# A change to a kernel

A Trainium2 kernel in raw Bass. Each change is traced through the code before it is run; then its result is given, and at the end why.

## The inputs

The reference program's inputs, by name, type and shape:

~~~text
L0_attn_x: float16 [4, 512, 512]
L0_attn_Wq: float16 [512, 512]
L0_attn_Wk: float16 [512, 128]
L0_attn_Wv: float16 [512, 128]
L0_attn_Wo: float16 [512, 512]
L0_ffn_SU_ug: float32 [512]
L0_ffn_SU_dp: float32 [2048]
L0_ffn_Wscale_ug: float32 [4096]
L0_ffn_Wscale_dp: float32 [512]
L0_ffn_W_up: float32 [2048, 512]
L0_ffn_W_gate: float32 [2048, 512]
L0_ffn_W_down: float32 [512, 2048]
L1_attn_Wq: float32 [384, 512]
L1_attn_Wk: float32 [384, 512]
L1_attn_Wv: float32 [384, 512]
L1_attn_Wo: float32 [512, 384]
L1_attn_Wb: float32 [6, 512]
L1_attn_Wa: float32 [6, 512]
L1_attn_Wg: float32 [384, 512]
L1_attn_conv_q: float32 [384, 4]
L1_attn_conv_k: float32 [384, 4]
L1_attn_conv_v: float32 [384, 4]
L1_attn_o_norm_w: float32 [64]
L1_attn_A_log: float32 [6]
L1_attn_dt_bias: float32 [6]
L1_ffn_up_weight: float32 [2048, 512]
L1_ffn_down_weight: float32 [512, 2048]
L1_ffn_up_scale: float32 [2048]
L1_ffn_down_scale: float32 [512]
L1_ffn_output_scale: float32 [1]
~~~

## The kernel

This version passes the check below. Parts that the changes do not touch are left out, as marked.

~~~python
import concourse.bass as bass
from concourse import mybir
from contextlib import ExitStack
F32 = mybir.dt.float32
F16 = mybir.dt.float16
I32 = mybir.dt.int32
ALU = mybir.AluOpType
ACT = mybir.ActivationFunctionType
AX = mybir.AxisListType
P = 128
B, T, D = 4, 512, 512
KT = D // P
TT = T // P
NT = B * TT
NH, NKV = 32, 8
G = NH // NKV
DH = D // NH
VW = 2 * DH
SC = G * TT
INTER = 2048
FT = INTER // P
UG = 2 * FT
NCH = UG // 4
RAISE = 16.0
NU = B * NKV
STEPS = SC // 2
BSTEPS = NKV * STEPS
LAG = 9
SLOTS = 4
OT = KT + 1
FFN_STEP = 32
DOWN_END = (8, 16, 24, 32)
# ... lines 33 to 43 stand in the diff
        b, m = t // BSTEPS, t % BSTEPS
        if t % STEPS == 0 and 0 < t <= NU * STEPS:
            order.append(("mT", t // STEPS - 1))
        if t % 16 == Q_STEP and t // 16 + 1 < NU // 2:
            order.append(("q", t // 16 + 1))
        if m == V_STEP and b + 1 < B:
            order.append(("v", b + 1))
        if m == K_STEP and b + 1 < B:
            order.append(("k", b + 1))
        if b and m in OUT_STEP:
            order.append(("wo", (b - 1) * TT + OUT_STEP.index(m)))
    return {k: n for n, k in enumerate(order)}
def layer0(nc, d, x1_dram):
    ctx = ExitStack()
    with ctx:
        def sb(name, shape, dt):
            return ctx.enter_context(nc.sbuf_tensor(name, shape, dt))
        def sem(name):
            return ctx.enter_context(nc.semaphore(name))
        bank = [ctx.enter_context(nc.psum_tensor(f"bank{i}", [P, 512], F32)) for i in range(8)]
        SA, SB, OB, GB, MISC = bank[0:2], bank[2:4], bank[4], bank[5:7], bank[7]
        ident = sb("ident", [P, P], F16)
# ... lines 66 to 71 stand in the diff
        wo = sb("wo", [P, KT, D], F16)
        ug_hi = sb("ug_hi", [P, KT, 2 * INTER], F16)
        ug_lo = sb("ug_lo", [P, KT, 2 * INTER], F16)
        dn = sb("dn", [P, FT, D], F32)
        su_raw = sb("su_raw", [P, KT], F32)
        sud = sb("sud", [P, FT], F32)
        sudn = sb("sudn", [P, FT], F32)
        wsc = sb("wsc", [P, UG], F32)
        wsd = sb("wsd", [P, D], F32)
        amax = sb("amax", [P, 1 + NCH], F32)
        amaxa = sb("amaxa", [P, 1 + NCH], F32)
        powr = sb("powr", [P, 1 + NCH], F32)
        invp = sb("invp", [P, 1 + NCH], F32)
        sun = sb("sun", [P, KT], F32)
        suc = sb("suc", [P, 2, KT], F32)
        usc = sb("usc", [P, UG], F32)
        gsc = sb("gsc", [P, FT], F32)
        hsc = sb("hsc", [P, FT], F32)
        xnT = sb("xnT", [P, KT, B * T], F16)
        st = sb("st", [P, NT, 6], F32)
        mv = sb("mv", [P, NT, 2], F32)
        sd = sb("sd", [P, NT], F32)
# ... lines 94 to 102 stand in the diff
        kst = sb("kst", [P, T], F16)
        qB = sb("qB", [P, 2, T], F16)
        mS = sb("mS", [P, 2, TT, P], F16)
        probs = sb("probs", [P, 2 * G, T], F16)
# ... lines 107 to 109 left out
        otok = sb("otok", [P, SC, 32], F16)
        oT = sb("oT", [P, OT, T], F16)
        tg = sb("tg", [P, T], F32)
        fd = sb("fd", [P, 2, D], F32)
# ... lines 114 to 157 stand in the diff
                sp.wait_ge(S["mb_took"], MB["k", b] + 1)
                if u < SLOTS:
                    sp.wait_ge(S["slots_set"], 2)
                else:
                    sp.wait_ge(S["sb_ps"], (u - SLOTS + 1) * SC)
                for j in range(G):
                    r = 64 * (u % 2) + DH * j
                    sp.dma_start(qs[32 * j:32 * j + DH, slot, :], qst[r:r + DH, u // 2 % 2, :]).then_inc(S[f"heads_in{slot}"], 16)
# ... lines 166 to 173 stand in the diff
                    tt = OUT_STEP.index(m)
                    n = b * TT + tt
                    if n >= 2:
# ... lines 177 to 181 left out
                    sp.wait_ge(S["x1_ready"], n + 1)
                    sp.dma_start(x1_dram[b, tt], x1[:, tt % 2, :]).then_inc(S[f"x1_out{tt % 2}"], 16)
            sp.wait_ge(S["x1_out0"], 16 * NT // 2)
# ... lines 185 to 213 stand in the diff
                v.tensor_scalar(amaxa[:, c:c + 1], amaxa[:, c:c + 1], 1e-30, None, ALU.max).then_inc(S["pow_a"], 1)
                v.wait_ge(S["pow_a"], 3 * c + 1)
                v.tensor_scalar(powr[:, c:c + 1].bitcast(I32), amaxa[:, c:c + 1].bitcast(I32), 0x7F800000, None,
                                ALU.bitwise_and).then_inc(S["pow_a"], 1)
                v.wait_ge(S["pow_a"], 3 * c + 2)
                v.reciprocal(invp[:, c:c + 1], powr[:, c:c + 1]).then_inc(S["pow_a"], 1)
                v.wait_ge(S["pow_a"], 3 * c + 3)
            v.tensor_reduce(amax[:, 0:1], su_raw[:, :], AX.X, ALU.max,
                            apply_absolute_value=True).then_inc(S["amax_ready"], 1)
            power_of_two(0)
# ... lines 224 to 286 stand in the diff
                qt, j = divmod(i, G)
                v.tensor_reduce(mS[:, u % 2, qt, 32 * j + DH:32 * j + DH + 1], SA[n % 2][:, :], AX.X,
                                ALU.max).then_inc(S["max_done"], 1)
            def q_aug(u):
                v.wait_ge(S["mb_full"], MB["mT", u] + 1)
                v.wait_ge(S[f"heads_in{u % SLOTS}"], 128 * (u // SLOTS + 1))
                if u >= 2:
                    v.wait_ge(S["sb_ps"], (u - 1) * SC)
                v.tensor_tensor(qB[:, u % 2, :], qs[:, u % SLOTS, :], MISC[:, :].bitcast(F16)[:, 0:T],
# ... lines 296 to 305 stand in the diff
                                       ALU.mult, ALU.mult).then_inc(S["gb_took"], 1)
            def to_tokens(u):
                v.wait_ge(S["pv_done"], (u + 1) * TT)
# ... lines 309 to 311 left out
            def divide(u):
                g = u % NKV
                v.wait_ge(S["o_free"], u + 1)
                v.reciprocal(rl[:, :].rearrange("p (c d) -> p c d", d=1), oblk[:, :, DH:DH + 1]).then_inc(S["rl_ready"], 1)
# ... lines 316 to 321 left out
            def to_features(u):
                pair = u // 2
                v.wait_ge(S["o_done"], u + 1)
                if pair >= OT:
# ... lines 326 to 333 stand in the diff
            def second_gate(n):
                v.wait_ge(S["th_ready"], n + 1)
                v.scalar_tensor_tensor(th[:, n % 2, :], th[:, n % 2, :], 1.0, fd[:, n % 2, :],
                                       ALU.add, ALU.mult).then_inc(S["g2_done"], 1)
            def gated(n):
                v.wait_ge(S["g2_done"], n + 1)
                v.wait_ge(S["mb_full"], MB["wo", n] + 1)
                v.scalar_tensor_tensor(fd[:, n % 2, :], MISC[:, :], 0.5, th[:, n % 2, :],
                                       ALU.mult, ALU.mult).then_inc(S["mb_took"], 1)
            def residual(n):
                v.wait_ge(S["mb_took"], MB["wo", n] + 1)
# ... lines 345 to 357 stand in the diff
                    up_mul((t - 2) // BSTEPS, ((t - 2) % BSTEPS - FFN_STEP) // 2)
                if t % STEPS == 0 and 0 < t <= NU * STEPS:
                    q_aug(t // STEPS - 1)
                if t % STEPS == 2 and 0 <= t // STEPS - 2 < NU:
# ... lines 362 to 370 left out
                if b and m - 1 in OUT_STEP:
                    gated((b - 1) * TT + OUT_STEP.index(m - 1))
                if b and m - 2 in OUT_STEP:
# ... lines 374 to 405 stand in the diff
                    for slot in range(SLOTS):
                        a.wait_ge(S[f"heads_in{slot}"], 128 * (b * NKV // SLOTS))
                a.activation(kst[:, :], MISC[:, :], ACT.Copy).then_inc(S["mb_took"], 1)
            def evict_q(i):
                a.wait_ge(S["mb_full"], MB["q", i] + 1)
# ... lines 411 to 413 left out
                a.activation(qst[:, i % 2, :], MISC[:, :], ACT.Copy).then_inc(S["mb_took"], 1)
            def evict_v(b):
                a.wait_ge(S["mb_full"], MB["v", b] + 1)
                if b >= 2:
                    a.wait_ge(S["pv_done"], (b - 1) * NKV * TT)
                a.activation(vaug[:, b % 2, :, :, 0:DH], MISC[:, :].rearrange("p (t g c) -> p t g c", t=TT, g=NKV),
                             ACT.Copy).then_inc(S["mb_took"], 1)
            def exps(n):
                a.wait_ge(S["sb_ps"], n + 1)
                if n >= 2 * G:
                    a.wait_ge(S["pv_done"], n // G - 1)
# ... lines 425 to 449 stand in the diff
                if t % 16 == Q_STEP + 1 and t // 16 + 1 < NU // 2:
                    evict_q(t // 16 + 1)
                if m == V_STEP + 1 and b + 1 < B:
                    evict_v(b + 1)
                if m == K_STEP + 1 and b + 1 < B:
                    evict_k(b + 1)
                if b and m - 1 in DOWN_END:
# ... lines 457 to 491 stand in the diff
                pe.wait_ge(S["mb_took"], MB["q", i])
                b, tile = divmod(i, KT)
                for kt in range(KT):
                    mm = pe.matmul(MISC[:, :], wq[:, kt, tile * P:(tile + 1) * P], xnb(b, kt), start=kt == 0, stop=kt == KT - 1)
                mm.then_inc(S["mb_full"], 1)
            def project_k(b):
                if b:
                    pe.wait_ge(S["mb_took"], MB["k", b])
# ... lines 500 to 502 left out
            def project_v(b):
                pe.wait_ge(S["mb_took"], MB["v", b])
                for tt in range(TT):
                    for kt in range(KT):
                        mm = pe.matmul(MISC[:, tt * P:(tt + 1) * P], xnT[:, kt, b * T + tt * P:b * T + (tt + 1) * P],
                                       wv[:, kt, :], start=kt == 0, stop=kt == KT - 1)
                mm.then_inc(S["mb_full"], 1)
            def project_o(n):
# ... lines 511 to 516 stand in the diff
                mm.then_inc(S["mb_full"], 1)
            def turn_maxima(u):
                pe.wait_ge(S["mb_took"], MB["mT", u])
                pe.wait_ge(S["max_done"], (u + 1) * SC)
                bk = MISC[:, :].bitcast(F16)
                for qt in range(TT):
                    mm = pe.transpose(bk[:, qt * P:(qt + 1) * P], mS[:, u % 2, qt, :], ident[:, :])
                mm.then_inc(S["mb_full"], 1)
            def score_a(n):
                u, i = divmod(n, SC)
                qt, j = divmod(i, G)
                pe.matmul(SA[n % 2][:, :], qs[32 * j:32 * j + 32, u % SLOTS, qt * P:(qt + 1) * P],
                          ks[32 * j:32 * j + 32, u % SLOTS, :], start=True, stop=True).then_inc(S["sa_ps"], 1)
# ... lines 530 to 534 left out
            def four_scores(t):
# ... lines 536 to 539 left out
                if second and (t - LAG) % STEPS == 0:
                    pe.wait_ge(S["mb_took"], MB["mT", (t - LAG) // STEPS] + 1)
# ... lines 542 to 551 left out
            def weigh(w):
# ... lines 553 to 557 left out
                if kt == 0 and g == 0:
                    pe.wait_ge(S["mb_took"], MB["v", b] + 1)
                for j in range(G):
                    mm = pe.matmul(OB[32 * j:32 * j + 32, :], vaug[:, b % 2, kt, g, :], probs[:, (G * w + j) % (2 * G), :],
# ... lines 562 to 571 stand in the diff
                mm = pe.matmul(GB[n % 2][:, :], w[:, kt, col:col + P], xnb(b, kt), start=r == 0, stop=r == 2 * KT - 1)
# ... lines 573 to 594 stand in the diff
                    if b < B and m >= FFN_STEP:
                        for r in range(KT * half, KT * half + KT):
                            ffn_mm(b, m - FFN_STEP, r)
                    if half == 0 and t % STEPS == 0 and 0 < t <= NU * STEPS:
                        turn_maxima(t // STEPS - 1)
                if t % 16 == Q_STEP and t // 16 + 1 < NU // 2:
                    project_q(t // 16 + 1)
                if m == V_STEP and b + 1 < B:
                    project_v(b + 1)
                if m == K_STEP and b + 1 < B:
                    project_k(b + 1)
# ... lines 606 to 617 left out
LEVELS = (4, 5, 6)
SYS = LH * NB
ORDER = (3, 4, 5, 0, 1, 2, 6, 7, 8)
# ... lines 621 to 625 left out
HT = 2048 // P
# ... lines 627 to 632 left out
        for tt in range(TT):
# ... lines 634 to 637 left out
        for tt in range(TT + 1):
# ... lines 639 to 655 left out
def layer1(nc, d, x1_dram, lt_dram, s_dram, t_dram, out_dram):
    VI, AI = bank_order()
    ctx = ExitStack()
    with ctx:
        def sb(name, shape, dt=F32):
            return ctx.enter_context(nc.sbuf_tensor(name, shape, dt))
        def sem(name):
            return ctx.enter_context(nc.semaphore(name))
# ... lines 664 to 668 left out
        ident, upto, after, ones = (cmat[:, i, :] for i in range(4))
# ... lines 670 to 676 left out
        up = sb("up", [P, KT, 2048], F16)
        down = sb("down", [P, HT, D], F16)
# ... lines 679 to 694 left out
        st = sb("l1_st", [P, TT, 6])
        mv = sb("l1_mv", [P, TT, 2])
        rs0 = sb("rs0", [P, TT])
        rs = sb("l1_rs", [P, TT])
# ... lines 699 to 716 left out
        def quadrants(i):
            half = big[:, i].rearrange("p h c -> p (h c)")
# ... lines 719 to 729 left out
        fd, th, sqf, ba = ca, ct, yT[:, 0, :], yT[0:2 * LH, 1, :]
# ... lines 731 to 757 left out
        S = {n: sem("l1_" + n) for n in sum(OWN.values(), []) + [
            "const", "w_in0", "w_in1", "wo_in", "up_in0", "up_in1", "dn_in0", "dn_in1",
            "turns", "m_h", "m_r", "m_a", "m_p", "un_r", "w1h_r", "w1l_r", "up_r", "down_r",
            "pads", "usn_r", "dsc_r", "negA_r", "onw_r"]}
# ... lines 762 to 772 left out
        def _(sp):
            def load_x(n):
                sp.dma_start(xb, x1_dram[n].rearrange("t p n -> p t n")).then_inc(S["xb_in"], 16)
            load_x(0)
            for i in range(2):
                sp.dma_start(wst[:, 2 * i:2 * i + 2], d["w1"][:, 2 * i:2 * i + 2]).then_inc(S[f"w_in{i}"], 16)
# ... lines 779 to 786 left out
            sp.dma_start(dnst[0], d["downw"][:, 0:HT // 2]).then_inc(S["dn_in0"], 16)
            sp.wait_ge(S["up_r"], 1)
            sp.dma_start(dnst[1], d["downw"][:, HT // 2:]).then_inc(S["dn_in1"], 16)
            sp.dma_start(wo1[:, :, :], d["wo1"]).then_inc(S["wo_in"], 16)
            for b in range(B):
# ... lines 792 to 810 left out
                for par in range(2):
                    sp.dma_start(ssol[par * SYS:(par + 1) * SYS],
                                 s_dram.rearrange("(s q h) (b i) -> q (h b) s i", s=2, q=2, i=BS)[par]).then_inc(S["s_in"], 16)
# ... lines 814 to 837 left out
            sp.wait_ge(S["out0"], 16 * B * TT // 2)
            sp.wait_ge(S["out1"], 16 * B * TT // 2)
        @block.gpsimd
        def _(pool):
# ... lines 842 to 844 left out
            def rsqrt_var(n):
                pool.wait_ge(S["rs0_r"], n + 1)
                pool.tensor_tensor(rs[:, :], rs0[:, :], expo[:, 0:TT], ALU.pow).then_inc(S["rs_r"], 1)
# ... lines 848 to 858 left out
            def hidden(b, ht):
# ... lines 860 to 863 left out
                pool.tensor_tensor(hid[:, 1, ht, :], r32s[ht % 2][:, :], hid[:, 0, ht, :], ALU.subtract).then_inc(S["hid_r"], 1)
# ... lines 865 to 926 left out
        def _(v):
# ... lines 928 to 981 left out
            for b in range(B):
# ... lines 983 to 987 left out
                def conv(m):
                    n = b * NM + m
                    v.wait_ge(S["a_took"], AI[b, "pre", m] + 1)
                    src, c, cm = pre[:, m % 2, :], cas[m % 3], ORDER[m]
# ... lines 992 to 1164 left out
                    v.scalar_tensor_tensor(fd[:, :], take("wo", tt)[:, :], 0.5, th[:, :], ALU.mult, ALU.mult).then_inc(S["v_took"], 1)
# ... lines 1166 to 1169 left out
        def _(a):
            def turn_x(n, kts):
                for kt in kts:
                    a.wait_ge(S["a_full"], AI[n, "xT", kt] + 1)
                    a.activation(xT[:, kt, :, :].rearrange("p a b -> p (a b)"), abank[AI[n, "xT", kt] % 3][:, :].bitcast(F16), ACT.Copy).then_inc(S["a_took"], 1)
# ... lines 1175 to 1298 left out
        def _(pe):
            pe.wait_ge(S["const"], 16 * 12)
            def turn_x(n, kts):
                for kt in kts:
                    past(pe, "a_took", AI[n, "xT", kt] - 2)
                    pe.wait_ge(S["xl_r"], (n + 1) * TT)
                    bk = abank[AI[n, "xT", kt] % 3][:, :].bitcast(F16)
                    for i, t in enumerate((xh, xl)):
                        for tt in range(TT):
                            mm = pe.transpose(bk[:, i * T + tt * P:i * T + (tt + 1) * P], t[:, tt, kt * P:(kt + 1) * P], ident16[:, :])
                    mm.then_inc(S["a_full"], 1)
            turn_x(0, range(KT))
            for b in range(B):
# ... lines 1312 to 1395 left out
                for tt in range(TT):
# ... lines 1397 to 1410 left out
                    if tt == 1:
                        bk = afill("sT")
                        pe.wait_ge(S["small_r"], b * 5 + 3)
                        pe.transpose(bk[0:TT * LH, 0:P], sn.rearrange("p t h -> p (t h)"), ident).then_inc(S["a_full"], 1)
# ... lines 1415 to 1427 left out
                for tt in range(TT + 1):
# ... lines 1429 to 1433 left out
                    def product_X(lv):
# ... lines 1435 to 1437 left out
                        else:
                            pe.wait_ge(S["v_took"], VI[b, "Y", tt, lv - 1] + 1)
# ... lines 1440 to 1449 left out
                    def products_Y(lv):
                        fill, full, E, qs = ((vfill, "v_full", E4, 2), (afill, "a_full", E5, 1))[lv - LEVELS[0]]
# ... lines 1452 to 1454 left out
                        else:
                            pe.wait_ge(S["v_took"], VI[b, "YT", tt, lv - 1] + 1)
                        pe.wait_ge(S["v_took"], VI[b, "X", tt, lv] + 1)
# ... lines 1458 to 1532 left out
                for tt in range(TT):
# ... lines 1534 to 1544 left out
                    if tt == 0:
                        turn_y(TT - 1)
                        pe.wait_ge(S["wo_in"], 16)
# ... lines 1548 to 1554 left out
def host_layout(i):
# ... lines 1556 to 1567 left out
    wo = a["L0_attn_Wo"].reshape(KT, 2, G, DH, D).transpose(0, 2, 1, 3, 4)
    o["wo"] = c(rows(wo.reshape(D, D)))
    ug = np.concatenate([a["L0_ffn_W_up"], a["L0_ffn_W_gate"]], 0).T
# ... lines 1571 to 1593 left out
    o["blocks"] = c((r[:, None] % HD // BS == np.arange(HD)[None, :] // BS).astype(np.float32))
    o["hsel"] = c((np.arange(P)[:, None] // HD == np.arange(2)[None, :]).astype(np.float32))
    o["ident16"] = np.eye(P, dtype=np.float16)
    had = np.array([[1.0]], np.float32)
# ... lines 1598 to 1603 stand in the diff
    return o
def kernel(**inputs):
    import numpy as np
# ... lines 1607 to 1621 left out
~~~

## The check

Each version is built for the chip and then run in the instruction-level simulator with its race detector on. The run must end, and the outputs must be finite and agree with the reference within bounds. A version can fail by a data race, a semaphore race, a deadlock, NaN or inf, wrong values, a read of memory that it has not written, or a refusal by the build. The simulator fills memory that was never written with NaN and refuses most reads of bytes that still belong to an earlier tile.

## Change 1, to the kernel above

~~~diff
--- before.py
+++ after.py
@@ -33,11 +33,37 @@
 OUT_STEP = (17, 19, 28, 35)
 Q_STEP, V_STEP, K_STEP = 5, 43, 49
 TEND = B * BSTEPS + OUT_STEP[-1] + 4
-def gb_gate(b, ft):
-    return b * (2 * FT + TT) + 2 * ft
-def gb_down(n):
-    b, tt = divmod(n, TT)
-    return gb_gate(b, FT) + tt
+CHUNKS = (0, 4, 1, 5, 2, 6, 3, 7)
+PREP = 1
+DN_STEP = 28
+def gb_order():
+    order = [("xnT", n) for n in range(B * KT)]
+    for t in range(TEND):
+        b, m = t // BSTEPS, t % BSTEPS
+        if 0 <= t - PREP - 2 < NCH * KT:
+            order.append(("ug", t - PREP - 2))
+        if 0 <= t - DN_STEP < FT // 2:
+            order += [("dn", 2 * (t - DN_STEP)), ("dn", 2 * (t - DN_STEP) + 1)]
+        if b and m < FFN_STEP and m % 8 == 0:
+            order.append(("down", (b - 1) * TT + m // 8))
+        if b < B and m >= FFN_STEP:
+            order.append(("gu", b, m - FFN_STEP))
+    return {k: n for n, k in enumerate(order)}
+def dn_slots():
+    where, spare, steps = list(range(FT)), FT, []
+    for half in (0, 1):
+        for lv in range(3):
+            for a in range(8 * half, 8 * half + 8):
+                if not a >> lv & 1:
+                    steps.append((where[a], where[a + (1 << lv)], spare))
+                    where[a + (1 << lv)], spare = spare, where[a + (1 << lv)]
+    for a in range(8):
+        steps.append((where[a], where[a + 8], spare))
+        where[a + 8], spare = spare, where[a + 8]
+    home = [spare if w == FT else w for w in where]
+    return steps, where, home
+DN_STEPS, DN_FROM, DN_HOME = dn_slots()
+DN_TURN = [ft for a in range(8) for ft in (a, a + 8)]
 def misc_order():
     order = [("k", 0), ("q", 0), ("v", 0)]
     for t in range(TEND):
@@ -66,6 +92,7 @@
         onecol = sb("onecol", [P, 1], F32)
         epscol = sb("epscol", [P, 1], F32)
         had = sb("had", [P, P], F32)
+        nhad = sb("nhad", [P, P], F32)
         wq = sb("wq", [P, KT, NH * DH], F16)
         wk = sb("wk", [P, KT, NKV * DH], F16)
         wv = sb("wv", [P, KT, NKV * DH], F16)
@@ -94,9 +121,8 @@
         rs = sb("rs", [P, NT], F32)
         h = sb("h", [P, FT, T], F32)
         hflat = h[:, :, :].rearrange("p a b -> p (a b)")
-        wbuf = [hflat[:, i * 2048:(i + 1) * 2048].rearrange("p (k n) -> p k n", k=KT) for i in range(2)]
-        bfly = hflat[:, 4096:6144].rearrange("p (k n) -> p k n", k=KT)
-        bout = hflat[:, 6144:8192].rearrange("p (k n) -> p k n", k=KT)
+        bfly = [hflat[:, i * 2048:(i + 1) * 2048].rearrange("p (k n) -> p k n", k=KT) for i in range(2)]
+        wbuf = [hflat[:, i * 2048:(i + 1) * 2048].rearrange("p (k n) -> p k n", k=KT) for i in range(2, 4)]
         qs = sb("qs", [P, SLOTS, T], F16)
         ks = sb("ks", [P, SLOTS, T], F16)
         qst = sb("qst", [P, 2, T], F16)
@@ -114,44 +140,46 @@
         th = sb("th", [P, 2, D], F32)
         xres = sb("xres", [P, 2, D], F16)
         x1 = th
-        dflat = dn[:, :, :].rearrange("p a b -> p (a b)").bitcast(F16).rearrange("p (i t n) -> p i t n", i=2, t=NT)
-        x16, xn = dflat[:, 0], dflat[:, 1]
+        def x16(b):
+            return ug_lo[:, :, CHUNKS[2 * b] * 512:(CHUNKS[2 * b] + 1) * 512]
+        def xn(b):
+            return ug_lo[:, :, CHUNKS[2 * b + 1] * 512:(CHUNKS[2 * b + 1] + 1) * 512]
+        def dn_slot(i):
+            return dn[:, i, :] if i < FT else fd[:, 0, :]
         S = {n: sem(n) for n in (
-            "x_in0", "x_in1", "x_in2", "x_in3", "const_in", "w_in0", "w_in1", "dn_in", "proj_in", "scal_in",
-            "stats", "mvr", "sd_ready", "rs_ready", "xn_ready", "xnT_ps", "xnT_ready",
-            "amax_ready", "amax_all", "pow_a", "pow_b", "suc_ready", "bf1", "bf2", "ug_ps", "ug_hi_ready", "ug_lo_ready",
-            "sc_ready", "dbf", "dn_ps", "dn_ready", "init", "slots_set", "heads_in0", "heads_in1", "heads_in2", "heads_in3",
+            "x_in0", "x_in1", "x_in2", "x_in3", "const_in", "w_in0", "w_in1", "dn_in0", "dn_in1", "proj_in", "wo_in", "scal_in",
+            "stats", "mvr", "sd_ready", "rs_ready", "xn_ready",
+            "amax_ready", "amax_all", "pow_a", "pow_b", "suc_ready", "bf1", "ug_hi_ready", "sc_ready", "dbf", "dn_ready",
+            "init", "slots_set", "heads_in0", "heads_in1", "heads_in2", "heads_in3",
             "sa_ps", "max_done", "sb_ps", "p_ready", "pv_done", "o_free", "rl_ready", "o_done", "oT_ready",
             "mb_full", "mb_took", "gb_full", "gb_took", "tanh_ready", "th_ready", "g2_done",
             "x1_ready", "x1_out0", "x1_out1", "xres_in0", "xres_in1")}
-        MB = misc_order()
+        MB, GO = misc_order(), gb_order()
         block = ctx.enter_context(nc.Block())
         @block.sync
         def _(sp):
-            for b in range(B):
-                sp.dma_start(x16[:, b * TT:(b + 1) * TT, :],
-                             d["x"][b].rearrange("(t p) n -> p t n", p=P)).then_inc(S[f"x_in{b}"], 16)
+            def load_x(b):
+                sp.dma_start(x16(b), d["x"][b].rearrange("(t p) n -> p t n", p=P)).then_inc(S[f"x_in{b}"], 16)
+            def load_chunk(p):
+                if p >= 2:
+                    sp.wait_ge(S["bf1"], (p - 1) * 2)
+                    sp.wait_ge(S["amax_ready"], p)
+                sp.dma_start(wbuf[p % 2], d["ug"][CHUNKS[p]]).then_inc(S[f"w_in{p % 2}"], 16)
+            load_x(0)
             sp.dma_start(ident[:, :], d["ident16"]).then_inc(S["const_in"], 16)
+            sp.dma_start(onecol[:, :], d["onecol"]).then_inc(S["const_in"], 16)
+            sp.dma_start(wk[:, :, :], d["wk"]).then_inc(S["proj_in"], 16)
+            sp.dma_start(wq[:, :, :], d["wq"]).then_inc(S["proj_in"], 16)
+            sp.dma_start(wv[:, :, :], d["wv"]).then_inc(S["proj_in"], 16)
+            for b in range(1, B):
+                load_x(b)
             sp.dma_start(had[:, :], d["had"]).then_inc(S["const_in"], 16)
-            sp.dma_start(onecol[:, :], d["onecol"]).then_inc(S["const_in"], 16)
+            sp.dma_start(nhad[:, :], d["nhad"]).then_inc(S["const_in"], 16)
             sp.dma_start(su_raw[:, :], d["su_ug"]).then_inc(S["scal_in"], 16)
             sp.dma_start(sud[:, :], d["su_dp"]).then_inc(S["scal_in"], 16)
             sp.dma_start(wsc[:, :], d["wscale_ug"]).then_inc(S["scal_in"], 16)
             sp.dma_start(wsd[:, :], d["wscale_dp"].partition_broadcast(P)).then_inc(S["scal_in"], 16)
-            def load_down():
-                sp.wait_ge(S["xnT_ps"], NT)
-                sp.dma_start(dn[:, :, :], d["down"]).then_inc(S["dn_in"], 16)
-            for c in range(NCH):
-                if c == 4:
-                    load_down()
-                if c >= 2:
-                    sp.wait_ge(S["bf1"], (c - 1) * 2)
-                    sp.wait_ge(S["amax_ready"], c)
-                sp.dma_start(wbuf[c % 2], d["ug"][c]).then_inc(S[f"w_in{c % 2}"], 16)
-            sp.dma_start(wq[:, :, :], d["wq"]).then_inc(S["proj_in"], 16)
-            sp.dma_start(wk[:, :, :], d["wk"]).then_inc(S["proj_in"], 16)
-            sp.dma_start(wv[:, :, :], d["wv"]).then_inc(S["proj_in"], 16)
-            sp.dma_start(wo[:, :, :], d["wo"]).then_inc(S["proj_in"], 16)
+            load_chunk(0)
             def load_heads(u):
                 b, g, slot = u // NKV, u % NKV, u % SLOTS
                 sp.wait_ge(S["mb_took"], MB["q", u // 2] + 1)
@@ -166,8 +194,15 @@
                     sp.dma_start(ks[32 * j:32 * j + DH, slot, :], kst[DH * g:DH * g + DH, :]).then_inc(S[f"heads_in{slot}"], 16)
             load_heads(0)
             load_heads(1)
+            load_chunk(1)
             for t in range(TEND):
                 b, m = t // BSTEPS - 1, t % BSTEPS
+                if t in (1, 3):
+                    sp.dma_start(dn[:, 4 * (t - 1):4 * (t - 1) + 8, :], d["down"][:, 4 * (t - 1):4 * (t - 1) + 8, :]).then_inc(S[f"dn_in{t // 2}"], 16)
+                if t == 5:
+                    sp.dma_start(wo[:, :, :], d["wo"]).then_inc(S["wo_in"], 16)
+                if (t - PREP - 2) % 4 == 0 and 2 <= (t - PREP - 2) // 4 + 2 < NCH:
+                    load_chunk((t - PREP - 2) // 4 + 2)
                 if t % STEPS == STEPS - 2 and 1 < t // STEPS + 2 < NU:
                     load_heads(t // STEPS + 2)
                 if b >= 0 and m in OUT_STEP:
@@ -185,29 +220,54 @@
             sp.wait_ge(S["x1_out1"], 16 * NT // 2)
         @block.gpsimd
         def _(pool):
+            pool.memset(epscol[:, :], 1e-5).then_inc(S["init"], 1)
+            pool.memset(qs[:, :, :], 0.0).then_inc(S["slots_set"], 1)
             pool.memset(mS[:, :, :, :], 0.0).then_inc(S["init"], 1)
             pool.memset(vaug[:, :, :, :, :], 1.0).then_inc(S["init"], 1)
-            pool.memset(epscol[:, :], 1e-5).then_inc(S["init"], 1)
-            pool.memset(qs[:, :, :], 0.0).then_inc(S["slots_set"], 1)
-            for c in range(1 + NCH):
+            def all_reduce(c):
                 pool.wait_ge(S["amax_ready"], c + 1)
                 pool.partition_all_reduce(amaxa[:, c:c + 1], amax[:, c:c + 1], P,
                                           bass.bass_isa.ReduceOp.max).then_inc(S["amax_all"], 1)
+            def dn_pair(k):
+                if k in (0, 12):
+                    pool.wait_ge(S[f"dn_in{k // 12}"], 16)
+                a, b, spare = DN_STEPS[k]
+                if k:
+                    pool.wait_ge(S["dbf"], 2 * k)
+                pool.tensor_tensor(dn_slot(spare), dn_slot(a), dn_slot(b), ALU.subtract).then_inc(S["dbf"], 1)
+                pool.tensor_tensor(dn_slot(a), dn_slot(a), dn_slot(b), ALU.add).then_inc(S["dbf"], 1)
+            all_reduce(0)
+            all_reduce(1)
+            for p in range(1, NCH):
+                all_reduce(1 + p)
+                for k in range(5 * (p - 1), min(5 * p, len(DN_STEPS))):
+                    dn_pair(k)
         @block.vector
         def _(v):
-            for tt in range(NT):
-                if tt % TT == 0:
-                    v.wait_ge(S[f"x_in{tt // TT}"], 16)
-                v.bn_stats(st[:, tt, :], x16[:, tt, :]).then_inc(S["stats"], 1)
-            for tt in range(NT):
-                v.wait_ge(S["stats"], tt + 1)
-                v.bn_aggr(mv[:, tt, :], st[:, tt, :]).then_inc(S["mvr"], 1)
-            v.wait_ge(S["sd_ready"], 1)
-            v.reciprocal(rs[:, :], sd[:, :]).then_inc(S["rs_ready"], 1)
-            v.wait_ge(S["rs_ready"], 1)
-            for tt in range(NT):
-                v.tensor_scalar(xn[:, tt, :], x16[:, tt, :], mv[:, tt, 0:1], rs[:, tt:tt + 1],
-                                ALU.subtract, ALU.mult).then_inc(S["xn_ready"], 1)
+            def statistics(b):
+                v.wait_ge(S[f"x_in{b}"], 16)
+                for tt in range(TT):
+                    v.bn_stats(st[:, b * TT + tt, :], x16(b)[:, tt, :]).then_inc(S["stats"], 1)
+                for tt in range(b * TT, (b + 1) * TT):
+                    v.wait_ge(S["stats"], tt + 1)
+                    v.bn_aggr(mv[:, tt, :], st[:, tt, :]).then_inc(S["mvr"], 1)
+            def normalise(b):
+                bs = slice(b * TT, (b + 1) * TT)
+                v.wait_ge(S["sd_ready"], b + 1)
+                v.reciprocal(rs[:, bs], sd[:, bs]).then_inc(S["rs_ready"], 1)
+                v.wait_ge(S["rs_ready"], b + 1)
+                for tt in range(TT):
+                    n = b * TT + tt
+                    v.tensor_scalar(xn(b)[:, tt, :], x16(b)[:, tt, :], mv[:, n, 0:1], rs[:, n:n + 1],
+                                    ALU.subtract, ALU.mult).then_inc(S["xn_ready"], 1)
+            statistics(0)
+            statistics(1)
+            normalise(0)
+            statistics(2)
+            normalise(1)
+            statistics(3)
+            normalise(2)
+            normalise(3)
             v.wait_ge(S["scal_in"], 16 * 4)
             def power_of_two(c):
                 v.wait_ge(S["amax_all"], c + 1)
@@ -224,63 +284,41 @@
             v.tensor_scalar(sun[:, :], su_raw[:, :], invp[:, 0:1], RAISE, ALU.mult, ALU.mult).then_inc(S["pow_b"], 1)
             v.tensor_scalar(sudn[:, :], sud[:, :], float(INTER) ** -0.5, None, ALU.mult).then_inc(S["sc_ready"], 1)
             v.wait_ge(S["pow_b"], 1)
-            def low_halves(c):
-                for kt in range(KT):
-                    n = KT * c + kt
-                    v.wait_ge(S["ug_hi_ready"], n + 1)
-                    v.scalar_tensor_tensor(ug_lo[:, kt, c * 512:(c + 1) * 512], bank[n % 4][:, :],
-                                           suc[:, c % 2, kt:kt + 1], ug_hi[:, kt, c * 512:(c + 1) * 512],
-                                           ALU.mult, ALU.subtract).then_inc(S["ug_lo_ready"], 1)
-            for c in range(NCH):
-                par = c % 2
-                w = wbuf[par]
-                v.wait_ge(S[f"w_in{par}"], 16 * (c // 2 + 1))
-                v.tensor_reduce(amax[:, 1 + c:2 + c], w, AX.XY, ALU.max,
+            def chunk_max(p):
+                v.wait_ge(S[f"w_in{p % 2}"], 16 * (p // 2 + 1))
+                v.tensor_reduce(amax[:, 1 + p:2 + p], wbuf[p % 2], AX.XY, ALU.max,
                                 apply_absolute_value=True).then_inc(S["amax_ready"], 1)
-                if c:
-                    v.wait_ge(S["bf2"], 2 * c)
-                wp = w.rearrange("p (a s) n -> p a s n", s=2)
-                tp = bfly.rearrange("p (a s) n -> p a s n", s=2)
+            def chunk_pairs(p):
+                if p >= 2:
+                    v.wait_ge(S["gb_full"], GO["ug", KT * (p - 2) + KT - 1] + 1)
+                wp = wbuf[p % 2].rearrange("p (a s) n -> p a s n", s=2)
+                tp = bfly[p % 2].rearrange("p (a s) n -> p a s n", s=2)
                 v.tensor_tensor(tp[:, :, 0, :], wp[:, :, 0, :], wp[:, :, 1, :], ALU.add).then_inc(S["bf1"], 1)
                 v.tensor_tensor(tp[:, :, 1, :], wp[:, :, 0, :], wp[:, :, 1, :], ALU.subtract).then_inc(S["bf1"], 1)
-                if c:
-                    low_halves(c - 1)
-                    v.wait_ge(S["ug_ps"], KT * c)
-                v.wait_ge(S["bf1"], 2 * (c + 1))
-                v.tensor_tensor(bout[:, 0:2, :], bfly[:, 0:2, :], bfly[:, 2:4, :], ALU.add).then_inc(S["bf2"], 1)
-                v.tensor_tensor(bout[:, 2:4, :], bfly[:, 0:2, :], bfly[:, 2:4, :], ALU.subtract).then_inc(S["bf2"], 1)
-                power_of_two(c + 1)
-                if c > 1:
-                    v.wait_ge(S["ug_hi_ready"], KT * (c - 1))
-                    v.wait_ge(S["ug_lo_ready"], KT * (c - 1))
-                v.tensor_scalar(suc[:, par, :], sun[:, :], invp[:, c + 1:c + 2], None, ALU.mult).then_inc(S["suc_ready"], 1)
-                v.tensor_scalar(usc[:, 4 * c:4 * c + 4], wsc[:, 4 * c:4 * c + 4], powr[:, c + 1:c + 2],
+            def chunk_scales(p):
+                c, par = CHUNKS[p], p % 2
+                power_of_two(p + 1)
+                if p > 1:
+                    v.wait_ge(S["gb_took"], GO["ug", KT * (p - 2) + KT - 1] + 1)
+                v.tensor_scalar(suc[:, par, :], sun[:, :], invp[:, p + 1:p + 2], None, ALU.mult).then_inc(S["suc_ready"], 1)
+                v.tensor_scalar(usc[:, 4 * c:4 * c + 4], wsc[:, 4 * c:4 * c + 4], powr[:, p + 1:p + 2],
                                 float(D) ** -0.5 / RAISE, ALU.mult, ALU.mult).then_inc(S["sc_ready"], 1)
-                v.wait_ge(S["sc_ready"], 2 * c + 2)
-                v.wait_ge(S["suc_ready"], c + 1)
+                v.wait_ge(S["sc_ready"], 2 * p + 2)
+                v.wait_ge(S["suc_ready"], p + 1)
                 v.tensor_scalar(usc[:, 4 * c:4 * c + 4], usc[:, 4 * c:4 * c + 4], powr[:, 0:1],
                                 None, ALU.mult).then_inc(S["sc_ready"], 1)
-            low_halves(NCH - 1)
-            v.wait_ge(S["sc_ready"], 2 * NCH + 1)
-            v.tensor_scalar(gsc[:, :], usc[:, FT:UG], 0.5, None, ALU.mult).then_inc(S["sc_ready"], 1)
-            v.scalar_tensor_tensor(hsc[:, :], usc[:, 0:FT], 0.5, usc[:, FT:UG], ALU.mult, ALU.mult).then_inc(S["sc_ready"], 1)
-            v.wait_ge(S["dn_in"], 16)
-            v.wait_ge(S["xnT_ps"], NT)
-            v.wait_ge(S["ug_ps"], KT * NCH)
-            src, dst = dn, h
-            for lv in range(3):
-                a = src[:, :, :].rearrange("p (a s c) n -> p a s (c n)", s=2, c=1 << lv)
-                o = dst[:, :, :].rearrange("p (a s c) n -> p a s (c n)", s=2, c=1 << lv)
-                if lv:
-                    v.wait_ge(S["dbf"], 2 * lv)
-                v.tensor_tensor(o[:, :, 0, :], a[:, :, 0, :], a[:, :, 1, :], ALU.add).then_inc(S["dbf"], 1)
-                v.tensor_tensor(o[:, :, 1, :], a[:, :, 0, :], a[:, :, 1, :], ALU.subtract).then_inc(S["dbf"], 1)
-                src, dst = dst, src
-            v.wait_ge(S["dbf"], 6)
-            for i in range(0, FT // 2, 2):
-                lo, hi = slice(i, i + 2), slice(i + FT // 2, i + FT // 2 + 2)
-                v.tensor_tensor(dn[:, lo, :], h[:, lo, :], h[:, hi, :], ALU.add).then_inc(S["dbf"], 1)
-                v.tensor_tensor(dn[:, hi, :], h[:, lo, :], h[:, hi, :], ALU.subtract).then_inc(S["dbf"], 1)
+            def low_half(n):
+                p, kt = divmod(n, KT)
+                c, k = CHUNKS[p], GO["ug", n]
+                v.wait_ge(S["ug_hi_ready"], n + 1)
+                v.wait_ge(S["gb_took"], k)
+                v.scalar_tensor_tensor(ug_lo[:, kt, c * 512:(c + 1) * 512], GB[k % 2][:, :],
+                                       suc[:, p % 2, kt:kt + 1], ug_hi[:, kt, c * 512:(c + 1) * 512],
+                                       ALU.mult, ALU.subtract).then_inc(S["gb_took"], 1)
+            def gate_scales():
+                v.wait_ge(S["sc_ready"], 2 * NCH + 1)
+                v.tensor_scalar(gsc[:, :], usc[:, FT:UG], 0.5, None, ALU.mult).then_inc(S["sc_ready"], 1)
+                v.scalar_tensor_tensor(hsc[:, :], usc[:, 0:FT], 0.5, usc[:, FT:UG], ALU.mult, ALU.mult).then_inc(S["sc_ready"], 1)
             def row_max(n):
                 v.wait_ge(S["sa_ps"], n + 1)
                 u, i = divmod(n, SC)
@@ -296,10 +334,13 @@
                                 ALU.subtract).then_inc(S["mb_took"], 1)
             def gate_mul(b, ft):
                 v.wait_ge(S["tanh_ready"], b * FT + ft + 1)
-                n = gb_gate(b, ft)
+                n = GO["gu", b, 2 * ft]
+                v.wait_ge(S["gb_took"], n)
                 v.scalar_tensor_tensor(tg[:, :], tg[:, :], 1.0, GB[n % 2][:, :], ALU.add, ALU.mult).then_inc(S["gb_took"], 1)
             def up_mul(b, ft):
-                n = gb_gate(b, ft) + 1
+                n = GO["gu", b, 2 * ft + 1]
+                if b == 0 and ft == 0:
+                    v.wait_ge(S["sc_ready"], 2 * NCH + 3)
                 v.wait_ge(S["gb_took"], n)
                 v.wait_ge(S["gb_full"], n + 1)
                 v.scalar_tensor_tensor(h[:, ft, :], GB[n % 2][:, :], hsc[:, ft:ft + 1], tg[:, :],
@@ -326,8 +367,9 @@
                     v.wait_ge(S["mb_full"], MB["wo", ((pair - OT) // KT) * TT + TT - 1] + 1)
                 v.transpose(oT[:, pair % OT, :], otok[:, :, :].rearrange("p c d -> p (c d)")).then_inc(S["oT_ready"], 1)
             def scale_down(n):
-                k = gb_down(n)
+                k = GO["down", n]
                 v.wait_ge(S["gb_full"], k + 1)
+                v.wait_ge(S["gb_took"], k)
                 if n >= 2:
                     v.wait_ge(S["x1_ready"], n - 1)
                 v.tensor_tensor(fd[:, n % 2, :], GB[k % 2][:, :], wsd[:, :], ALU.mult).then_inc(S["gb_took"], 1)
@@ -345,13 +387,22 @@
                 v.wait_ge(S[f"xres_in{n % 2}"], 16 * (n // 2 + 1))
                 v.tensor_tensor(x1[:, n % 2, :], fd[:, n % 2, :], xres[:, n % 2, :], ALU.add).then_inc(S["x1_ready"], 1)
             v.wait_ge(S["init"], 3)
-            v.wait_ge(S["dn_ready"], FT)
-            v.wait_ge(S["sc_ready"], 2 * NCH + 3)
             for t in range(TEND):
                 b, m = t // BSTEPS, t % BSTEPS
                 if t < NU * STEPS:
                     row_max(2 * t)
                     row_max(2 * t + 1)
+                p, r = divmod(t - PREP, 4)
+                if r == 2 and 0 <= p < NCH:
+                    chunk_scales(p)
+                    if p == NCH - 1:
+                        gate_scales()
+                if 0 <= t - PREP - 3 < NCH * KT:
+                    low_half(t - PREP - 3)
+                if r == 0 and 0 <= p < NCH:
+                    chunk_max(p)
+                if r == 1 and 0 <= p < NCH:
+                    chunk_pairs(p)
                 if b < B and m > FFN_STEP and m % 2:
                     gate_mul(b, (m - FFN_STEP) // 2)
                 if t > FFN_STEP + 1 and (t - 2) // BSTEPS < B and (t - 2) % BSTEPS >= FFN_STEP and t % 2 == 0:
@@ -374,32 +425,34 @@
                     residual((b - 1) * TT + OUT_STEP.index(m - 2))
         @block.scalar
         def _(a):
-            a.wait_ge(S["init"], 3)
-            a.wait_ge(S["mvr"], NT)
-            a.activation(sd[:, :], mv[:, :, 1], ACT.Sqrt, bias=epscol[:, :]).then_inc(S["sd_ready"], 1)
-            for b in range(B):
+            a.wait_ge(S["const_in"], 32)
+            a.wait_ge(S["slots_set"], 1)
+            a.activation(ks[:, :, :], qs[:, :, :], ACT.Identity, bias=onecol[:, :]).then_inc(S["slots_set"], 1)
+            a.wait_ge(S["init"], 1)
+            def deviations(b):
+                bs = slice(b * TT, (b + 1) * TT)
+                a.wait_ge(S["mvr"], (b + 1) * TT)
+                a.activation(sd[:, bs], mv[:, bs, 1], ACT.Sqrt, bias=epscol[:, :]).then_inc(S["sd_ready"], 1)
+            def evict_x(b):
                 for kt in range(KT):
                     n = b * KT + kt
-                    a.wait_ge(S["xnT_ps"], n + 1)
-                    a.activation(xnT[:, kt, b * T:(b + 1) * T], bank[4 + n % 4][:, :].bitcast(F16)[:, 0:T],
-                                 ACT.Copy).then_inc(S["xnT_ready"], 1)
-            for c in range(NCH):
-                a.wait_ge(S["suc_ready"], c + 1)
-                for kt in range(KT):
-                    n = KT * c + kt
-                    a.wait_ge(S["ug_ps"], n + 1)
-                    a.activation(ug_hi[:, kt, c * 512:(c + 1) * 512], bank[n % 4][:, :], ACT.Copy,
-                                 scale=suc[:, c % 2, kt:kt + 1]).then_inc(S["ug_hi_ready"], 1)
-            a.wait_ge(S["sc_ready"], 1)
-            for n in range(FT):
-                q, r = divmod(n, 4)
-                ft = 2 * q + r % 2 + (FT // 2) * (r // 2)
-                a.wait_ge(S["dn_ps"], n + 1)
-                a.activation(dn[:, ft, :], bank[4 + n % 4][:, :], ACT.Copy,
-                             scale=sudn[:, ft:ft + 1]).then_inc(S["dn_ready"], 1)
-            a.wait_ge(S["const_in"], 48)
-            a.wait_ge(S["sc_ready"], 2 * NCH + 3)
-            a.activation(ks[:, :, :], qs[:, :, :], ACT.Identity, bias=onecol[:, :]).then_inc(S["slots_set"], 1)
+                    a.wait_ge(S["gb_full"], n + 1)
+                    a.activation(xnT[:, kt, b * T:(b + 1) * T], GB[n % 2][:, :].bitcast(F16)[:, 0:T],
+                                 ACT.Copy).then_inc(S["gb_took"], 1)
+            def high_half(n):
+                p, kt = divmod(n, KT)
+                c, k = CHUNKS[p], GO["ug", n]
+                a.wait_ge(S["suc_ready"], p + 1)
+                a.wait_ge(S["gb_full"], k + 1)
+                a.activation(ug_hi[:, kt, c * 512:(c + 1) * 512], GB[k % 2][:, :], ACT.Copy,
+                             scale=suc[:, p % 2, kt:kt + 1]).then_inc(S["ug_hi_ready"], 1)
+            def evict_dn(n):
+                ft, k = DN_TURN[n], GO["dn", n]
+                a.wait_ge(S["sc_ready"], 1)
+                a.wait_ge(S["gb_full"], k + 1)
+                a.wait_ge(S["gb_took"], k)
+                a.activation(dn[:, DN_HOME[ft], :], GB[k % 2][:, :], ACT.Copy,
+                             scale=sudn[:, ft:ft + 1]).then_inc(S["gb_took"], 1)
             def evict_k(b):
                 a.wait_ge(S["mb_full"], MB["k", b] + 1)
                 if b:
@@ -425,25 +478,40 @@
                 a.activation(probs[:, n % (2 * G), :], SB[n % 2][:, :], ACT.Exp,
                              scale=float(DH) ** -0.5).then_inc(S["p_ready"], 1)
             def tanh_gate(b, ft):
-                n = gb_gate(b, ft)
+                n = GO["gu", b, 2 * ft]
+                if b == 0 and ft == 0:
+                    a.wait_ge(S["sc_ready"], 2 * NCH + 3)
                 a.wait_ge(S["gb_full"], n + 1)
                 if ft:
-                    a.wait_ge(S["gb_took"], n)
+                    a.wait_ge(S["gb_took"], GO["gu", b, 2 * ft - 1] + 1)
                 elif b:
-                    a.wait_ge(S["gb_took"], gb_gate(b - 1, FT))
+                    a.wait_ge(S["gb_took"], GO["gu", b - 1, 2 * FT - 1] + 1)
                 a.activation(tg[:, :], GB[n % 2][:, :], ACT.Tanh, scale=gsc[:, ft:ft + 1]).then_inc(S["tanh_ready"], 1)
             def tanh_down(n):
-                a.wait_ge(S["gb_took"], gb_down(n) + 1)
+                a.wait_ge(S["gb_took"], GO["down", n] + 1)
                 if n >= 2:
                     a.wait_ge(S[f"x1_out{n % 2}"], 16 * (n // 2))
                 a.activation(th[:, n % 2, :], fd[:, n % 2, :], ACT.Tanh, scale=0.5).then_inc(S["th_ready"], 1)
+            deviations(0)
+            deviations(1)
+            evict_x(0)
+            deviations(2)
             evict_k(0)
             evict_q(0)
+            deviations(3)
+            a.wait_ge(S["init"], 3)
             evict_v(0)
+            for b in range(1, B):
+                evict_x(b)
             for t in range(TEND):
                 b, m = t // BSTEPS, t % BSTEPS
                 if b < B and m > FFN_STEP and m % 2:
                     tanh_gate(b, (m - FFN_STEP) // 2)
+                if 0 <= t - PREP - 2 < NCH * KT:
+                    high_half(t - PREP - 2)
+                if 0 <= t - DN_STEP < FT // 2:
+                    evict_dn(2 * (t - DN_STEP))
+                    evict_dn(2 * (t - DN_STEP) + 1)
                 if 0 <= t - LAG < NU * STEPS:
                     exps(2 * (t - LAG))
                     exps(2 * (t - LAG) + 1)
@@ -457,35 +525,32 @@
                     tanh_down((b - 1) * TT + DOWN_END.index(m - 1))
         @block.tensor
         def _(pe):
-            pe.wait_ge(S["const_in"], 48)
-            for b in range(B):
+            pe.wait_ge(S["const_in"], 32)
+            def turn_x(b):
                 pe.wait_ge(S["xn_ready"], (b + 1) * TT)
                 for kt in range(KT):
                     n = b * KT + kt
-                    if n >= 4:
-                        pe.wait_ge(S["xnT_ready"], n - 3)
-                    bk = bank[4 + n % 4][:, :].bitcast(F16)
+                    if n >= 2:
+                        pe.wait_ge(S["gb_took"], n - 1)
+                    bk = GB[n % 2][:, :].bitcast(F16)
                     for tt in range(TT):
-                        mm = pe.transpose(bk[:, tt * P:(tt + 1) * P], xn[:, b * TT + tt, kt * P:(kt + 1) * P], ident[:, :])
-                    mm.then_inc(S["xnT_ps"], 1)
-            for c in range(NCH):
-                pe.wait_ge(S["bf2"], 2 * (c + 1))
-                for kt in range(KT):
-                    n = KT * c + kt
-                    if n >= 4:
-                        pe.wait_ge(S["ug_lo_ready"], n - 3)
-                    pe.matmul(bank[n % 4][:, :], had[:, :], bout[:, kt, :], start=True, stop=True).then_inc(S["ug_ps"], 1)
-            pe.wait_ge(S["xnT_ready"], NT)
-            for n in range(FT):
-                q, r = divmod(n, 4)
-                ft = 2 * q + r % 2 + (FT // 2) * (r // 2)
-                pe.wait_ge(S["dbf"], 6 + 2 * q + 1 + r // 2)
-                if n >= 4:
-                    pe.wait_ge(S["dn_ready"], n - 3)
-                pe.matmul(bank[4 + n % 4][:, :], had[:, :], dn[:, ft, :], start=True, stop=True).then_inc(S["dn_ps"], 1)
-            pe.wait_ge(S["proj_in"], 64)
-            pe.wait_ge(S["dn_ready"], FT)
-            pe.wait_ge(S["ug_lo_ready"], KT * NCH)
+                        mm = pe.transpose(bk[:, tt * P:(tt + 1) * P], xn(b)[:, tt, kt * P:(kt + 1) * P], ident[:, :])
+                    mm.then_inc(S["gb_full"], 1)
+            def transform_ug(n):
+                p, o = divmod(n, KT)
+                k = GO["ug", n]
+                if n == 0:
+                    pe.wait_ge(S["const_in"], 64)
+                pe.wait_ge(S["gb_took"], k - 1)
+                pe.wait_ge(S["bf1"], 2 * (p + 1))
+                pe.matmul(GB[k % 2][:, :], had[:, :], bfly[p % 2][:, o % 2, :], start=True, stop=False)
+                pe.matmul(GB[k % 2][:, :], (had, nhad)[o // 2][:, :], bfly[p % 2][:, 2 + o % 2, :],
+                          start=False, stop=True).then_inc(S["gb_full"], 1)
+            def transform_dn(n):
+                ft, k = DN_TURN[n], GO["dn", n]
+                pe.wait_ge(S["gb_took"], k - 1)
+                pe.wait_ge(S["dbf"], 2 * (len(DN_STEPS) - 7 + n // 2))
+                pe.matmul(GB[k % 2][:, :], had[:, :], dn_slot(DN_FROM[ft]), start=True, stop=True).then_inc(S["gb_full"], 1)
             def xnb(b, kt):
                 return xnT[:, kt, b * T:(b + 1) * T]
             def project_q(i):
@@ -511,6 +576,8 @@
                 b, tt = divmod(n, TT)
                 pe.wait_ge(S["mb_took"], MB["wo", n])
                 pe.wait_ge(S["oT_ready"], (b + 1) * KT)
+                if n == 0:
+                    pe.wait_ge(S["wo_in"], 16)
                 for kt in range(KT):
                     mm = pe.matmul(MISC[:, :], oT[:, (b * KT + kt) % OT, tt * P:(tt + 1) * P], wo[:, kt, :],
                                    start=kt == 0, stop=kt == KT - 1)
@@ -562,10 +629,12 @@
                                    start=kt == 0, stop=kt == TT - 1)
                 mm.then_inc(S["pv_done"], 1)
             def ffn_mm(b, c, r):
-                n = gb_gate(b, 0) + c
+                n = GO["gu", b, c]
                 ft, up = divmod(c, 2)
-                if r == 0 and n >= 2:
+                if r == 0:
                     pe.wait_ge(S["gb_took"], n - 1)
+                    if b == 0 and ft % 4 == 0:
+                        pe.wait_ge(S["gb_took"], GO["ug", 4 * (2 * (ft // 4) + 1 - up) + KT - 1] + 1)
                 kt, part = divmod(r, 2)
                 w = (ug_hi, ug_lo)[part]
                 col = ft * P + (0 if up else INTER)
@@ -573,22 +642,32 @@
                 if r == 2 * KT - 1:
                     mm.then_inc(S["gb_full"], 1)
             def down_mm(n, ft):
-                k = gb_down(n)
+                k = GO["down", n]
                 if ft == 0:
                     pe.wait_ge(S["gb_took"], k - 1)
-                    pe.wait_ge(S["gb_took"], gb_gate(n // TT, FT))
-                mm = pe.matmul(GB[k % 2][:, :], h[:, ft, n % TT * P:(n % TT + 1) * P], dn[:, ft, :], start=ft == 0, stop=ft == FT - 1)
+                    pe.wait_ge(S["gb_took"], GO["gu", n // TT, 2 * FT - 1] + 1)
+                mm = pe.matmul(GB[k % 2][:, :], h[:, ft, n % TT * P:(n % TT + 1) * P], dn[:, DN_HOME[ft], :], start=ft == 0, stop=ft == FT - 1)
                 if ft == FT - 1:
                     mm.then_inc(S["gb_full"], 1)
+            turn_x(0)
+            pe.wait_ge(S["proj_in"], 48)
+            pe.wait_ge(S["gb_took"], KT)
             project_k(0)
             project_q(0)
             project_v(0)
+            for b in range(1, B):
+                turn_x(b)
             for t in range(TEND):
                 b, m = t // BSTEPS, t % BSTEPS
                 if t < NU * STEPS + LAG:
                     four_scores(t)
                 if t % 2 and t > LAG and (t - LAG - 2) // 2 < NU * TT:
                     weigh((t - LAG - 2) // 2)
+                if 0 <= t - PREP - 2 < NCH * KT:
+                    transform_ug(t - PREP - 2)
+                if 0 <= t - DN_STEP < FT // 2:
+                    transform_dn(2 * (t - DN_STEP))
+                    transform_dn(2 * (t - DN_STEP) + 1)
                 for half in range(2):
                     if b and m < FFN_STEP:
                         down_mm((b - 1) * TT + m // 8, 2 * (m % 8) + half)
@@ -1598,6 +1677,7 @@
     while had.shape[0] < P:
         had = np.block([[had, had], [had, -had]])
     o["had"] = c(had.astype(np.float32))
+    o["nhad"] = c(-had.astype(np.float32))
     one = np.zeros((P, 1), np.float32)
     one[DH::32] = 1.0
     o["onecol"] = one
~~~

### Trace

1. Hunks in order.
- Helpers: `gb_order` (GO), `CHUNKS`, `PREP = 1`, `DN_STEP = 28`, and `dn_slots` numbering in-place butterfly steps.
- Buffers: new `nhad`; `bfly` doubled over h slots 0-7, `wbuf` over slots 8-15; x16/xn move into `ug_lo` chunks; fd[:, 0] is the spare dn slot.
- Semaphores: several dropped; `wo_in`, `dn_in0/1` added; `gb_took` now raised by ACT and DVE.
- SP: loads reordered, chunk/down/wo loads spread over t; `const_in` has four DMAs.
- Pool: memsets reordered; `all_reduce` interleaved with `dn_pair`.
- DVE: per-batch statistics; chunk work and `low_half` inside the t loop.
- ACT: `deviations`, `evict_x`, `high_half`, `evict_dn`.
- PE: `turn_x`, `transform_ug`, `transform_dn` on the two GB banks; new ffn waits; `DN_HOME`.
- Host: `nhad`.

2. Constants. SC = 16, STEPS = 8, BSTEPS = 64, NU = 32, KT = 4, NCH = 8, FT = 16. GO starts with 16 xnT entries (0-15). From t = 3 one "ug" entry per step: ug n gets 16 + n until t = 28. At t = 28 the order is ug25 = 41, dn0 = 42, dn1 = 43. At t = 29: ug26 = 44, dn2 = 45, dn3 = 46.

3. x16/xn aliasing. x16(0) is chunk 0 of ug_lo, xn(0) chunk 4. Could `low_half` overwrite xn before the transposes read it? It waits `gb_took` >= 16, which needs all sixteen `evict_x`, each behind its `gb_full`. The reads are over.

4. h aliasing. `up_mul(0, 0)` writes h slot 0, under bfly[0], whose last readers are ug24-27. It waits `gb_full` n+1 with n the index of gu(0,1) at t = 33, later in PE order than ug27. wbuf[1] is last read by `chunk_pairs(7)` at t = 30; PE waits for its `bf1` increments before ug28, and the `up_mul` calls that write h slots 12-15 wait for later `gb_full` counts. No conflict.

5. Chunk reloads. `load_chunk(2)` waits bf1 >= 2 and amax_ready >= 2. chunk_max(0) makes amax_ready 2 (su was 1) and chunk_pairs(0) makes bf1 2. `load_chunk(7)` waits 12 and 7, chunk 5's values. Right.

6. const_in. SP issues ident, onecol, later had and nhad, with no wait among them, all on `const_in`. ACT and PE wait 32 of 64. The Trainium skill's page "DMA: Bandwidth & Descriptors" says two in-flight DMAs sharing one semaphore can satisfy a wait before the earlier has landed, and that completion is not FIFO per issuing engine. So had's increments could stand in for onecol's. This is a real hole of the semaphore kind; whether it shows depends on timing or on how the detector treats one queue. proj_in 48, scal_in 64 and wo_in 16 are full counts.

7. gb_took with two writers. low_half waits `gb_took` k before raising it; evict_dn waits k; gate_mul waits n; up_mul n; scale_down k. Every increment is chained, so values are unambiguous.

8. dn butterflies. Each half has 3 × 4 = 12 steps, then 8 more: 32 in all. `dn_pair(k)` raises dbf by 2. `transform_dn(0)` and (1) need 2*(32-7+0) = 50, i.e. step 24 finished. Step 24 falls under p = 5, behind `all_reduce(6)`, needing chunk_max(5) at t = 21. That is available by t = 28. dn_in0 covers slots 0-7, dn_in1 8-15; k = 12 waits the second.

9. The ug pipeline at a middle trip. At step t, PE does ug(t-3), ACT does high_half(t-3), DVE does low_half(t-4), one step later. At t = 27: PE transform_ug(24), k = 40, waits gb_took 39. low_half(22), k = 38, raises it to 39 at DVE t = 26. PE at t = 27 has already issued four_scores(27), so DVE reaches t = 26 freely. This keeps one step of slack and two banks suffice.

10. t = 28, the first step with dn. Does the same slack hold?
- PE: four_scores(28), then transform_ug(25), k = 41, waits 40: low_half(23) at DVE t = 27. Passes.
- `transform_dn(0)`: k = 42, waits gb_took 41: low_half(24), at DVE t = 28. Its row_max(56), (57) need sa_ps 58, given by four_scores(28). Passes.
- `transform_dn(1)`: k = 43, waits `gb_took` >= 42. That value comes only from the taker of entry 41, `low_half(25)`.
- `low_half(t - PREP - 3)` equals 25 at t = 29. In the DVE body `row_max(2 * t)`, that is row_max(58), comes first and waits `sa_ps` >= 59.

11. Who supplies sa_ps 59? score_a(58). The body of `four_scores` is left out in part, so is it possible that scores run ahead? The passing DVE loop takes rows 2t and 2t+1 at each t < 256. PE calls four_scores from t = 0 with the second half delayed by LAG, up to NU * STEPS + LAG, which fits two first scores at step t. The two SA banks also leave no room for scores 58 and 59 before rows 56 and 57 are reduced. Thus score_a(58) belongs to four_scores(29), behind transform_dn(1) in the in-order PE stream.

12. Any other escape? evict_dn(0) on ACT waits gb_took 42 too, so it hangs on the same low_half(25) and cannot raise the count. high_half(25) on ACT precedes it and completes, but raises ug_hi_ready only. Pool and SP do not touch gb_took. The cycle is closed: PE t = 28 waits DVE t = 29's low_half; DVE t = 29 waits PE t = 29's scores.

13. Remaining places, briefly. `nhad` is loaded, and the first transform waits const_in 64. The accumulating pair uses start then stop on one bank. ffn at ft = 0 waits ug chunk positions p = 1 for gate, p = 0 for up: CHUNKS[1] = 4 is gate columns, CHUNKS[0] = 0 up columns. fd[:, 0] as spare is first used by scale_down in batch 1, after the dn work. These hold.

14. Weighing. The cycle at t = 28 does not depend on timing: with gb_took at 41, PE waits for 42 and DVE waits for sa_ps 59. The const_in wait of 32 among four DMAs is a possible semaphore fault that might be reported earlier, but it is not certain. A pass would need scores issued ahead of what the printed loops suggest. The forecast is a hang.

Verdict before the run: it deadlocks (chance of passing: 7 in 100).

### Result

The version failed with a semaphore race.

~~~text
SemaphoreRace: Activation (I-2970) waits for semaphore $104 const_in >= 32, which can be met by SP (I-53) (incremented it to 16), SP (I-54) (incremented it to 32) and also by SP (I-54) (incremented it to 32), SP (I-61) (incremented it to 48): on hardware the wait may pass after either.
~~~

## Trying a fix

Step 6 found it: SP's I-53 and I-54 load ident and onecol, I-61 likely had, all on const_in ($104), so Activation's I-2970 can pass 32 early. A repair can give the pairs separate semaphores. Steps 10 to 12's cycle, and one early write over Pool's input, are mended too.

~~~diff
--- before.py
+++ after.py
@@ -36,5 +36,5 @@
 CHUNKS = (0, 4, 1, 5, 2, 6, 3, 7)
 PREP = 1
-DN_STEP = 28
+DN_STEP = 35
 def gb_order():
     order = [("xnT", n) for n in range(B * KT)]
@@ -58,5 +58,5 @@
                     steps.append((where[a], where[a + (1 << lv)], spare))
                     where[a + (1 << lv)], spare = spare, where[a + (1 << lv)]
-    for a in range(8):
+    for a in (0, 2, 3, 4, 5, 6, 7, 1):
         steps.append((where[a], where[a + 8], spare))
         where[a + 8], spare = spare, where[a + 8]
@@ -64,5 +64,5 @@
     return steps, where, home
 DN_STEPS, DN_FROM, DN_HOME = dn_slots()
-DN_TURN = [ft for a in range(8) for ft in (a, a + 8)]
+DN_TURN = [ft for a in (0, 2, 3, 4, 5, 6, 7, 1) for ft in (a, a + 8)]
 def misc_order():
     order = [("k", 0), ("q", 0), ("v", 0)]
@@ -148,5 +148,5 @@
             return dn[:, i, :] if i < FT else fd[:, 0, :]
         S = {n: sem(n) for n in (
-            "x_in0", "x_in1", "x_in2", "x_in3", "const_in", "w_in0", "w_in1", "dn_in0", "dn_in1", "proj_in", "wo_in", "scal_in",
+            "x_in0", "x_in1", "x_in2", "x_in3", "const_in", "had_in", "w_in0", "w_in1", "dn_in0", "dn_in1", "proj_in", "wo_in", "scal_in",
             "stats", "mvr", "sd_ready", "rs_ready", "xn_ready",
             "amax_ready", "amax_all", "pow_a", "pow_b", "suc_ready", "bf1", "ug_hi_ready", "sc_ready", "dbf", "dn_ready",
@@ -174,6 +174,6 @@
             for b in range(1, B):
                 load_x(b)
-            sp.dma_start(had[:, :], d["had"]).then_inc(S["const_in"], 16)
-            sp.dma_start(nhad[:, :], d["nhad"]).then_inc(S["const_in"], 16)
+            sp.dma_start(had[:, :], d["had"]).then_inc(S["had_in"], 16)
+            sp.dma_start(nhad[:, :], d["nhad"]).then_inc(S["had_in"], 16)
             sp.dma_start(su_raw[:, :], d["su_ug"]).then_inc(S["scal_in"], 16)
             sp.dma_start(sud[:, :], d["su_dp"]).then_inc(S["scal_in"], 16)
@@ -541,5 +541,5 @@
                 k = GO["ug", n]
                 if n == 0:
-                    pe.wait_ge(S["const_in"], 64)
+                    pe.wait_ge(S["had_in"], 32)
                 pe.wait_ge(S["gb_took"], k - 1)
                 pe.wait_ge(S["bf1"], 2 * (p + 1))
~~~

Both waits for 32 now count every increment of their semaphore. DN_STEP = 35 puts each dn transform after the last "ug" entry, with its bank's taker reachable once four_scores(t) is issued. evict_dn(2) wrote DN_HOME[1] = 9, which dn_pair(31) still reads; taking pair 1 last puts that write behind dbf 64. The risk is a left-out wait that the later dn entries close into a cycle, or another hidden race, such as Pool's in-place add behind its subtract. Chance of passing: 68 in 100.

The patched version passed the check.

The race is gone and the run ended. Giving had and nhad `had_in` cures the fault. The order of pair 1 and `DN_STEP = 35` were not tested alone, so neither is proven needed. The latter gives up the overlap of down transforms with the last "ug" entries. "Both waits for 32" is false: there are three, two on `const_in` and one on `had_in`. The patched version was not run on a chip.

## Why change 1 failed

Among DMAs that each add 16 to one semaphore, an increment that a wait does not count is safe only when ordered after the wait or after the increments counted; had's was ordered after neither. The kernel before the change waited for 48, the total of its three DMAs.

A chip could be harmed: by "DMA: Bandwidth & Descriptors", completion is not FIFO per issuing engine. A late ident hurts the PE transposes, a late onecol the `bias=onecol[:, :]`. Neither wrong read was run.

The trace in hindsight. Step 6 found the fault and the right page, then wrote "whether it shows depends on timing". Step 14 ranked it below the hang as "not certain". That was unchecked: 32 of a possible 64, with no wait between the SP issues, is ambiguous on the printed code alone. The wait also opens the Scalar queue, long before t = 28.

The hang of steps 10 to 12 follows the printed waits, but no run showed it, and it leans on inference about `four_scores`. The patched version moves the down transforms past the last "ug" entry, so its pass does not test that reading.

Steps 8 and 13 counted butterflies and cleared the spare without following `DN_HOME`. In the failing version `where[1]` stays 16, so the home of ft 1 is the slot freed only by butterfly step 31. `evict_dn(2)`, at t = 29, stands behind a `dbf` wait of 52 on PE, while Pool may still have to read that slot. That is a likely data race; no run showed it.

To carry over. When a change adds DMAs to a shared semaphore or lowers a wait on it, compare each threshold with the total that can be in flight; a partial count names no particular DMA, unless the increments left uncounted are ordered after the wait or after the increments counted. Rank such a wait by where it stands in its queue.
